# A change to a kernel

A Trainium2 kernel in Tile for eight cores. Each change is traced through the code before it is run; then its result is given, and at the end why.

## The inputs

From the reference program:

~~~python
kernel_name = 'mk_macaron_d1_jaxref_r4_767e16'
_drawn_inputs = setup_float32
def setup_float32(seed: int=0):
    np.random.seed(seed)
    _w = jnp.asarray
    def _L0_attn_setup():
        import jax, jax.numpy as jnp
        import numpy as np
        EMBED = 256
        HEADS = 16
        key = jax.random.key(0)
        ks = jax.random.split(key, 6)
        N, S = (1, 1024)
        half = EMBED // 2
        x = jax.random.normal(ks[0], (N, S, EMBED), dtype=jnp.float32)
        Wq = jax.random.normal(ks[1], (half, half), dtype=jnp.float32) * 0.02
        Wk = jax.random.normal(ks[2], (half, half), dtype=jnp.float32) * 0.02
        Wv = jax.random.normal(ks[3], (half, half), dtype=jnp.float32) * 0.02
        Wo = jax.random.normal(ks[4], (EMBED, half), dtype=jnp.float32) * 0.02
        bo = jnp.zeros((EMBED,), dtype=jnp.float32)
        return {'x': x, 'Wq': Wq, 'Wk': Wk, 'Wv': Wv, 'Wo': Wo, 'bo': bo}
    _L0_attn_in = _L0_attn_setup()
    def _L0_ffn_setup():
        import jax, jax.numpy as jnp
        import numpy as np
        B, N, D = (4, 512, 256)
        SPARSITY = 0.01
        key = jax.random.key(0)
        k1, k2, k3 = jax.random.split(key, 3)
        x = jax.random.normal(k1, (B, N, D), dtype=jnp.float32)
        spatial = jax.random.normal(k2, (D, D), dtype=jnp.float32) * 0.02
        freq = jnp.fft.fft(spatial, axis=-1)
        k = int(D * SPARSITY)
        mag = jnp.abs(freq)
        kth = jax.lax.top_k(mag, k)[0][:, -1:]
        w_sparse = jnp.where(mag >= kth, freq, 0.0 + 0j)
        bias = jax.random.normal(k3, (D,), dtype=jnp.float32) * 0.01
        return {'x': x, 'w_freq_real': jnp.real(w_sparse).astype(jnp.float32), 'w_freq_imag': jnp.imag(w_sparse).astype(jnp.float32), 'bias': bias}
    _L0_ffn_in = _L0_ffn_setup()
    _d = {'L0_attn_x': _L0_attn_in['x'], 'L0_attn_Wq': _L0_attn_in['Wq'], 'L0_attn_Wk': _L0_attn_in['Wk'], 'L0_attn_Wv': _L0_attn_in['Wv'], 'L0_attn_Wo': _L0_attn_in['Wo'], 'L0_attn_bo': _L0_attn_in['bo'], 'L0_ffn_w_freq_real': _L0_ffn_in['w_freq_real'], 'L0_ffn_w_freq_imag': _L0_ffn_in['w_freq_imag'], 'L0_ffn_bias': _L0_ffn_in['bias']}
    _x0 = _d['L0_attn_x']
    _d['L0_attn_x'] = jax.random.normal(jax.random.fold_in(jax.random.key(0), 1), (8, 512, 256), dtype=_x0.dtype)
    del _x0
    return _d
def setup_float32(seed=0):
    import zlib
    import numpy as np
    out = dict(_drawn_inputs(seed))
    spreads = {'L0_attn_bo': (0.0, 0.1)}
    factors = {'L0_attn_Wq': 8.0,
     'L0_attn_Wk': 8.0,
     'L0_attn_Wv': 8.0,
     'L0_attn_Wo': 8.0,
     'L0_ffn_bias': 6.884}
    for name, (base, spread) in spreads.items():
        noise = np.random.default_rng([zlib.crc32(name.encode()), seed]).standard_normal(out[name].shape)
        drawn = base * np.exp(spread * noise) if base else spread * noise
        out[name] = jnp.asarray(drawn.astype(out[name].dtype))
    for name, factor in factors.items():
        out[name] = (out[name] * factor).astype(out[name].dtype)
    return out
def setup_inputs():
    return {k: jnp.asarray(v).astype(jnp.bfloat16) for k, v in setup_float32(0).items()}
~~~

## The kernel

This version passes the check below. Lines that stand in the diff are not repeated here, as marked.

~~~python
import numpy as np
import ml_dtypes
import concourse.bass as bass
import concourse.tile as tile
from concourse import mybir
BF = mybir.dt.bfloat16
F32 = mybir.dt.float32
ALU = mybir.AluOpType
ACTF = mybir.ActivationFunctionType
# ... lines 10 to 285 stand in the diff
~~~

## The check

Each version is built for the chip and then run in the instruction-level simulator with its race detector on. The run must end, and the outputs must be finite and agree with the reference within bounds. A version can fail by a data race, a semaphore race, a deadlock, NaN or inf, wrong values, a read of memory that it has not written, or a refusal by the build. The simulator fills memory that was never written with NaN and refuses most reads of bytes that still belong to an earlier tile. Tile gives a tile its slot at its first write; tiles of one tag take their slots in the order in which the code first writes them, while other ready work may be reordered; a deadlock over slots is found when the kernel is built. The race detector takes semaphore waits and drains, with what follows from them, as order. Queue order serves between TensorE's matmuls and transposes, except in the row-tile case below; on another engine it does not order a compute instruction's write after an earlier compute instruction's read, whatever the distance. It also counts as data races, when nothing orders them, two engines on one PSUM bank and 32-partition quadrant, reads included; two matmuls from different row tiles of one tiling mode into one bank and quadrant; and two Pool instructions in which different Q7 cores both read or both write the same 16 partitions, the cores being counted from each operand's start partition. A wait on an engine's compute instruction covers its earlier compute instructions. Most reads of SBUF or PSUM bytes last written under another tensor's name are refused, padding included.

## Change 1, to the kernel above

~~~diff
--- before.py
+++ after.py
@@ -10,276 +10,384 @@
 PSUM = bass.MemoryType.PSUM
 S, D, HD = 512, 256, 128
 EPS = 1e-5
+BANK = 2048
 def input_shard_spec():
     return {"L0_attn_x": (("core_a", "core_b", "hbm"), None, None)}
 def _dft_table():
     n = np.arange(256)
     th = 2.0 * np.pi * ((n[:, None] * n[None, :]) % 256) / 256.0
     c, s = np.cos(th), np.sin(th)
-    return np.concatenate([s, c, -s], axis=1).astype(ml_dtypes.bfloat16)
+    c1 = c.copy()
+    c1[0, :] = 0.0
+    first = np.concatenate([c1[:128], s[:128]], axis=1)
+    second = np.concatenate([c[128:], s[128:]], axis=1)
+    return np.concatenate([first, second, c[:128]], axis=1).astype(ml_dtypes.bfloat16)
 def _small_table():
-    ident = np.eye(128)
     p = np.arange(128)
-    head_mask = ((p[:, None] % 32) // 8 == np.arange(4)[None, :]).astype(np.float64)
-    pad = np.zeros((128, 4))
-    return np.concatenate([ident, head_mask, pad], axis=1).astype(ml_dtypes.bfloat16)
+    diags = [np.diag(((p % 32) // 8 == j).astype(np.float64)) for j in range(4)]
+    rows = np.zeros((128, 128))
+    rows[0, :] = 0.5
+    rows[1, :] = 1.0
+    return np.concatenate([np.eye(128)] + diags + [rows], axis=1).astype(ml_dtypes.bfloat16)
 def kernel(tc, ins, outs):
     nc = tc.nc
     x_in, out = ins["L0_attn_x"], outs[0]
     dft = nc.inline_tensor(_dft_table(), "dft_table")
     small = nc.inline_tensor(_small_table(), "small_table")
-    blocks = [(0, 256), (256, 128), (384, 128)]
     groups = [list(range(8))]
+    ET = mybir.EngineType
     with (
         tc.sbuf_pool(name="const", bufs=1) as cp,
         tc.sbuf_pool(name="work", bufs=1) as wp,
-        tc.sbuf_pool(name="ptiles", bufs=8) as pp,
+        tc.sbuf_pool(name="ptiles", bufs=12) as pp,
+        tc.sbuf_pool(name="tail", bufs=2) as tp,
+        tc.tile_pool(name="psum", bufs=1, space=PSUM) as ps,
+        tc.manual_schedule(engines={ET.PE, ET.Activation, ET.DVE, ET.Pool}),
     ):
+        def bank(name, b, shape, dtype=F32):
+            return ps.tile(shape, dtype, name=name, offset=b * BANK)
         nc.scalar.preload_act_table_set("natural_log_exp_and_others")
-        xs = cp.tile([128, 4, D], BF, name="xs")
+        cs = cp.tile([128, 1280], BF, name="cs")
+        wr = cp.tile([128, 2, D], BF, name="wr")
+        wi = cp.tile([128, 2, D], BF, name="wi")
+        xs = [cp.tile([128, 2, D], BF, name=f"xs{h}") for h in range(2)]
+        sm = cp.tile([128, 768], BF, name="sm")
         xv = x_in[0].rearrange("(t p) d -> p t d", p=128)
-        nc.sync.dma_start(out=xs[:, 0:2, :], in_=xv[:, 0:2, :])
-        wri = cp.tile([128, 2, 2, D], BF, name="wri")
-        nc.scalar.dma_start(out=wri[:, :, 0, :], in_=ins["L0_ffn_w_freq_real"].rearrange("(t p) o -> p t o", p=128))
-        nc.scalar.dma_start(out=wri[:, :, 1, :], in_=ins["L0_ffn_w_freq_imag"].rearrange("(t p) o -> p t o", p=128))
-        cs = cp.tile([128, 2, 768], BF, name="cs")
-        dv = dft.rearrange("(t p) c -> p t c", p=128)
-        nc.sync.dma_start(out=cs[:, 0, :], in_=dv[:, 0, :])
-        nc.scalar.dma_start(out=cs[:, 1, :], in_=dv[:, 1, :])
-        nc.sync.dma_start(out=xs[:, 2:4, :], in_=xv[:, 2:4, :])
-        sm = cp.tile([128, 136], BF, name="sm")
-        nc.gpsimd.dma_start(out=sm[:], in_=small[:, :])
-        ident = sm[:, 0:128]
+        nc.sync.dma_start(out=cs[:, 0:512], in_=dft[:, 0:512])
+        nc.scalar.dma_start(out=wr[:], in_=ins["L0_ffn_w_freq_real"].rearrange("(t p) o -> p t o", p=128))
+        nc.sync.dma_start(out=wi[:], in_=ins["L0_ffn_w_freq_imag"].rearrange("(t p) o -> p t o", p=128))
+        nc.scalar.dma_start(out=cs[:, 512:1024], in_=dft[:, 512:1024])
+        nc.sync.dma_start(out=xs[0][:], in_=xv[:, 0:2, :])
+        nc.scalar.dma_start(out=xs[1][:], in_=xv[:, 2:4, :])
+        nc.sync.dma_start(out=sm[:], in_=small[:, :])
+        nc.scalar.dma_start(out=cs[:, 1024:1280], in_=dft[:, 1024:1280])
+        rows = cp.tile([2, D], BF, name="rows")
+        nc.gpsimd.dma_start(out=rows[0:1, :], in_=ins["L0_ffn_bias"][None, :])
+        nc.gpsimd.dma_start(out=rows[1:2, :], in_=ins["L0_attn_bo"][None, :])
         wqkv = cp.tile([128, 3, HD], BF, name="wqkv")
         for i, n in enumerate(["L0_attn_Wq", "L0_attn_Wk", "L0_attn_Wv"]):
             nc.gpsimd.dma_start(out=wqkv[:, i, :], in_=ins[n][:, :])
         wo = cp.tile([128, 2, HD], BF, name="wo")
         nc.sync.dma_start(out=wo[:], in_=ins["L0_attn_Wo"].rearrange("(t p) h -> p t h", p=128))
-        bias_b = cp.tile([128, 2, D], BF, name="bias_b")
-        nc.sync.dma_start(out=bias_b[:, 0, :], in_=ins["L0_ffn_bias"][None, :].to_broadcast((128, D)))
-        nc.sync.dma_start(out=bias_b[:, 1, :], in_=ins["L0_attn_bo"][None, :].to_broadcast((128, D)))
+        bias_b = cp.tile([128, D], BF, name="bias_b")
+        nc.sync.dma_start(out=bias_b[:], in_=ins["L0_ffn_bias"][None, :].to_broadcast((128, D)))
+        bo_b = cp.tile([128, D], BF, name="bo_b")
+        nc.sync.dma_start(out=bo_b[:], in_=ins["L0_attn_bo"][None, :].to_broadcast((128, D)))
+        ident = sm[:, 0:128]
+        diags = sm[:, 128:640]
+        consts = sm[0:2, 640:768]
+        warm = cp.tile([128, 512], BF, name="warm")
+        nc.vector.memset(warm[:], 0.0)
         eps_t = cp.tile([128, 1], F32, name="eps_t")
         nc.vector.memset(eps_t[:], EPS)
+        nhalf = cp.tile([128, 1], F32, name="nhalf")
+        nc.vector.memset(nhalf[:], -0.5)
         vm = cp.tile([128, 4, 4, HD], BF, name="vm")
-        nc.gpsimd.memset(vm[:], 0.0)
         om = cp.tile([128, 4, HD], BF, name="om")
-        nc.gpsimd.memset(om[:], 0.0)
+        nc.vector.memset(vm[:], 0.0)
+        nc.vector.memset(om[:], 0.0)
         for j in range(4):
-            nc.gpsimd.memset(om[:, j, :].rearrange("p (c e) -> p c e", e=32)[:, :, 8 * j : 8 * j + 8], 1.0)
-        hm = cp.tile([128, 4], F32, name="hm")
-        nc.vector.tensor_copy(out=hm[:], in_=sm[:, 128:132])
-        nc.vector.memset(wri[0:1, 0, :, :], 0.0)
+            nc.vector.memset(om[:, j, :].rearrange("p (c e) -> p c e", e=32)[:, :, 8 * j : 8 * j + 8], 1.0)
         hb = cp.tile([128, D], F32, name="hb")
-        nc.gpsimd.tensor_scalar(out=hb[:], in0=bias_b[:, 0, :], scalar1=0.5, scalar2=0.0, op0=ALU.mult, op1=ALU.add)
-        xhb = wp.tile([128, 4, D], F32, name="xhb")
-        z1 = wp.tile([128, 4, D], BF, name="z1")
-        z1t = wp.tile([128, 2, S], BF, name="z1t")
-        mm_w = wp.tile([128, 2, D], BF, name="mm_w")
+        z1 = [wp.tile([128, D], BF, name=f"z1_{t}") for t in range(4)]
+        z1t = [wp.tile([128, 2, 256], BF, name=f"z1t{h}") for h in range(2)]
+        mm_w = [wp.tile([128, D], BF, name=f"mm_w{i}") for i in range(2)]
         womat = wp.tile([128, 2 * D], BF, name="womat")
-        wqkvt = wp.tile([128, 3, HD], BF, name="wqkvt")
-        at = wp.tile([128, 2, 512], BF, name="at")
-        x1 = wp.tile([128, 4, D], F32, name="x1")
-        x1b = wp.tile([128, 4, D], F32, name="x1b")
-        x1c = wp.tile([128, 4, D], BF, name="x1c")
+        wqm = wp.tile([128, 512], BF, name="wqm")
+        wkvt = wp.tile([128, 2, HD], BF, name="wkvt")
+        win = wp.tile([128, 2, D], BF, name="win")
+        at = [wp.tile([128, 512], BF, name=f"at{i}") for i in range(2)]
+        x1c = [wp.tile([128, D], BF, name=f"x1c{t}") for t in range(4)]
         x1ct = wp.tile([128, 2, S], BF, name="x1ct")
-        z2 = wp.tile([128, 4, HD], BF, name="z2")
-        z2t = wp.tile([128, S], BF, name="z2t")
-        qt = wp.tile([128, S], BF, name="qt")
-        ktm = wp.tile([128, 4, S], BF, name="ktm")
-        st1 = wp.tile([128, 4, 6], F32, name="st1")
-        mv1 = wp.tile([128, 4, 2], F32, name="mv1")
-        rs1 = wp.tile([128, 4, 1], F32, name="rs1")
-        st2 = wp.tile([128, 4, 6], F32, name="st2")
-        mv2 = wp.tile([128, 4, 2], F32, name="mv2")
-        rs2 = wp.tile([128, 4, 1], F32, name="rs2")
-        def rstd(dst, mv):
-            nc.scalar.activation(dst, mv, ACTF.Ln, bias=eps_t[:])
-            nc.scalar.activation(dst, dst, ACTF.Exp, scale=-0.5)
-        with tc.tile_pool(name="ps_pro", bufs=1, space=PSUM) as ps:
-            for t in range(4):
-                nc.vector.bn_stats(out=st1[:, t, :], in_=xs[:, t, :])
-                nc.vector.bn_aggr(out=mv1[:, t, :], in_=st1[:, t, :])
-                rstd(rs1[:, t, :], mv1[:, t, 1:2])
-                nc.vector.tensor_scalar(
-                    out=z1[:, t, :], in0=xs[:, t, :], scalar1=mv1[:, t, 0:1], scalar2=rs1[:, t, :],
-                    op0=ALU.subtract, op1=ALU.mult,
-                )
-                nc.gpsimd.tensor_add(out=xhb[:, t, :], in0=xs[:, t, :], in1=hb[:])
+        z2 = [wp.tile([128, HD], BF, name=f"z2_{t}") for t in range(4)]
+        z2t = [wp.tile([128, n], BF, name=f"z2t_{i}") for i, n in enumerate((128, 128, 256))]
+        kt_s = [wp.tile([128, n], BF, name=f"kt_{i}") for i, n in enumerate((128, 128, 256))]
+        qm = [wp.tile([128, 4, 128], BF, name=f"qm{b}") for b in range(4)]
+        mv1 = [wp.tile([128, 2, 2], F32, name=f"mv1_{h}") for h in range(2)]
+        rs1 = [wp.tile([128, 2], F32, name=f"rs1_{h}") for h in range(2)]
+        mv2 = [wp.tile([128, 2], F32, name=f"mv2_{t}") for t in range(4)]
+        rs2 = [wp.tile([128, 1], F32, name=f"rs2_{t}") for t in range(4)]
+        def z2t_of(t):
+            return z2t[t][:] if t < 2 else z2t[2][:, (t - 2) * 128 : (t - 1) * 128]
+        def k_of(t):
+            return kt_s[t][:] if t < 2 else kt_s[2][:, (t - 2) * 128 : (t - 1) * 128]
+        def rstd(dst, var, on_act=True):
+            if on_act:
+                nc.scalar.activation(dst, var, ACTF.Ln, bias=eps_t[:])
+                nc.scalar.activation(dst, dst, ACTF.Exp, scale=-0.5)
+            else:
+                nc.gpsimd.tensor_scalar(out=dst, in0=var, scalar1=EPS, scalar2=1.0, op0=ALU.add, op1=ALU.mult)
+                nc.gpsimd.tensor_tensor(out=dst, in0=dst, in1=nhalf[:], op=ALU.pow)
+        def stats(dst, src, name):
+            st = wp.tile([128, 6], F32, name=name)
+            nc.vector.bn_stats(out=st[:], in_=src)
+            return lambda: nc.vector.bn_aggr(out=dst, in_=st[:])
+        def xhat(t):
+            h, n = divmod(t, 2)
+            nc.vector.tensor_scalar(
+                out=z1[t][:], in0=xs[h][:, n, :], scalar1=mv1[h][:, n, 0:1], scalar2=rs1[h][:, n : n + 1],
+                op0=ALU.subtract, op1=ALU.mult,
+            )
+        def mm(out_, lhsT, rhs, start, stop, **kw):
+            nc.tensor.matmul(out_, lhsT=lhsT, rhs=rhs, start=start, stop=stop, skip_group_check=True, **kw)
+        wps = bank("wps", 0, [128, 512])
+        for _ in range(5):
+            mm(wps[:], warm[:, 0:128], warm[:], True, True)
+        nc.vector.tensor_scalar(out=win[:], in0=wi[:], scalar1=-1.0, scalar2=None, op0=ALU.mult)
+        pa = [bank(f"pa{i}", i, [128, 512]) for i in range(2)]
+        for kt in range(2):
+            c0 = 512 * kt
             for ot in range(2):
-                pa = ps.tile([128, 512], F32, name="pa", tag="pa", bufs=2)
+                mm(pa[ot][:], wr[:, kt, ot * 128 : ot * 128 + 128], cs[:, c0 : c0 + 512], kt == 0, False)
+            for ot in range(2):
                 osl = slice(ot * 128, ot * 128 + 128)
-                for n, (kt, ri) in enumerate([(0, 0), (0, 1), (1, 0), (1, 1)]):
-                    rhs = cs[:, kt, 256:768] if ri == 0 else cs[:, kt, 0:512]
-                    nc.tensor.matmul(pa[:], lhsT=wri[:, kt, ri, osl], rhs=rhs, start=n == 0, stop=n == 3)
-                nc.scalar.copy(out=at[:, ot, 0:256], in_=pa[:, 0:256])
-                nc.vector.tensor_copy(out=at[:, ot, 256:512], in_=pa[:, 256:512])
-            pm = ps.tile([128, 2, D], F32, name="pm")
+                mm(pa[ot][:, 0:256], wi[:, kt, osl], cs[:, c0 + 256 : c0 + 512], False, kt == 1)
+                mm(pa[ot][:, 256:512], win[:, kt, osl], cs[:, c0 : c0 + 256], False, kt == 1)
+        ag = [stats(mv1[0][:, n, :], xs[0][:, n, :], f"st1_{n}") for n in range(2)]
+        ag[0]()
+        ag[1]()
+        rstd(rs1[0][:], mv1[0][:, :, 1])
+        ag2 = stats(mv1[1][:, 0, :], xs[1][:, 0, :], "st1_2")
+        xhat(0)
+        xhat(1)
+        ag3 = stats(mv1[1][:, 1, :], xs[1][:, 1, :], "st1_3")
+        ag2()
+        ag3()
+        rstd(rs1[1][:], mv1[1][:, :, 1])
+        nc.scalar.copy(out=at[0][:], in_=pa[0][:])
+        nc.scalar.copy(out=at[1][:], in_=pa[1][:])
+        def z1_transpose(h):
+            pt = bank(f"pt{h}", 3, [128, 4, 128], BF)
+            for n in range(2):
+                for dt in range(2):
+                    nc.tensor.transpose(pt[:, 2 * dt + n, :], z1[2 * h + n][:, dt * 128 : dt * 128 + 128], ident)
+            nc.scalar.copy(out=z1t[h][:], in_=pt[:].rearrange("p (d n) f -> p d (n f)", d=2))
+        z1_transpose(0)
+        pm = [bank(f"pm{i}", 4 + i, [128, D]) for i in range(2)]
+        for n, (ot, ri) in enumerate([(0, 1), (0, 0), (1, 1), (1, 0)]):
             for jt in range(2):
-                for n, (ot, ri) in enumerate([(0, 0), (0, 1), (1, 0), (1, 1)]):
-                    lo = ri * 256 + jt * 128
-                    rhs = cs[:, ot, 512:768] if ri == 1 else cs[:, ot, 256:512]
-                    nc.tensor.matmul(
-                        pm[:, jt, :], lhsT=at[:, ot, lo : lo + 128], rhs=rhs,
-                        start=n == 0 and jt == 0, stop=n == 3, skip_group_check=True,
-                    )
-            nc.scalar.mul(out=mm_w[:, 0, :], in_=pm[:, 0, :], mul=0.5 / 256)
+                lo = ri * 256 + jt * 128
+                if ri == 1:
+                    rhs = cs[:, 512 * ot + 256 : 512 * ot + 512]
+                else:
+                    rhs = cs[:, 1024:1280] if ot == 0 else cs[:, 512:768]
+                mm(pm[jt][:], at[ot][:, lo : lo + 128], rhs, n == 0, n == 3)
+        xhat(2)
+        nc.scalar.mul(out=mm_w[0][:], in_=pm[0][:], mul=0.5 / 256)
+        nc.vector.tensor_scalar(out=mm_w[1][:], in0=pm[1][:], scalar1=0.5 / 256, scalar2=None, op0=ALU.mult)
+        xhat(3)
+        x1t = [bank("x1_0", 6, [128, D]), bank("x1_1", 7, [128, D]), bank("x1_23", 4, [128, 2, D])]
+        x1 = [x1t[0][:], x1t[1][:], x1t[2][:, 0, :], x1t[2][:, 1, :]]
+        def x1_pre(t, dst, with_bo, start):
+            h, n = divmod(t, 2)
+            mm(dst, ident, xs[h][:, n, :], start, False)
+            r = 2 if with_bo else 1
+            mm(dst, consts[0:r, :], rows[0:r, :], False, False)
+        def x1_main(t, dst, stop):
+            h, n = divmod(t, 2)
+            for dt in range(2):
+                mm(dst, z1t[h][:, dt, n * 128 : n * 128 + 128], mm_w[dt][:], False, stop and dt == 1)
+        pwq = bank("pwq", 0, [128, 512])
+        mm(pwq[:], wqkv[:, 0, :], diags, True, True)
+        pw = bank("pw", 2, [128, 512], BF)
+        for i in range(2):
+            nc.tensor.transpose(pw[:, i * 128 : i * 128 + 128], wqkv[:, 1 + i, :], ident)
+        for i in range(2):
+            nc.tensor.transpose(pw[:, 256 + i * 128 : 384 + i * 128], wo[:, i, :], ident)
+        for t in range(2):
+            x1_pre(t, x1[t], False, True)
+        for t in range(2):
+            x1_main(t, x1[t], True)
+        nc.scalar.copy(out=wqm[:], in_=pwq[:])
+        z1_transpose(1)
+        for t in (2, 3):
+            x1_pre(t, x1[t], False, t == 2)
+        for t in (2, 3):
+            x1_main(t, x1[t], True)
+        def ln2(t):
+            a = stats(mv2[t][:], x1[t], f"st2_{t}")
+            a()
+            rstd(rs2[t][:], mv2[t][:, 1:2], t < 2)
+        def z2_of(t):
             nc.vector.tensor_scalar(
-                out=mm_w[:, 1, :], in0=pm[:, 1, :], scalar1=0.5 / 256, scalar2=None, op0=ALU.mult
+                out=z2[t][:], in0=x1[t][:, 0:HD], scalar1=mv2[t][:, 0:1], scalar2=rs2[t][:],
+                op0=ALU.subtract, op1=ALU.mult,
             )
-            for t in range(4):
-                pt = ps.tile([128, 2, 128], BF, name="pt", tag="pt", bufs=2)
-                for dt in range(2):
-                    nc.tensor.transpose(pt[:, dt, :], z1[:, t, dt * 128 : dt * 128 + 128], ident)
-                nc.vector.tensor_copy(out=z1t[:, :, t * 128 : t * 128 + 128], in_=pt[:])
-            pw = ps.tile([128, 5, 128], BF, name="pw")
-            for i in range(3):
-                nc.tensor.transpose(pw[:, i, :], wqkv[:, i, :], ident)
-            for i in range(2):
-                nc.tensor.transpose(pw[:, 3 + i, :], wo[:, i, :], ident)
-            nc.scalar.copy(out=wqkvt[:], in_=pw[:, 0:3, :])
-            nc.scalar.copy(out=womat[:, 0:256], in_=pw[:, 3:5, :].rearrange("p a b -> p (a b)"))
-            pz = ps.tile([128, 4, HD], BF, name="pz")
-            for t in range(4):
-                pf = ps.tile([128, D], F32, name="pf", tag="pa", bufs=2)
-                for dt in range(2):
-                    nc.tensor.matmul(
-                        pf[:], lhsT=z1t[:, dt, t * 128 : t * 128 + 128], rhs=mm_w[:, dt, :], start=dt == 0, stop=dt == 1
-                    )
-                nc.vector.tensor_add(out=x1[:, t, :], in0=pf[:], in1=xhb[:, t, :])
-                nc.vector.bn_stats(out=st2[:, t, :], in_=x1[:, t, :])
-                nc.vector.bn_aggr(out=mv2[:, t, :], in_=st2[:, t, :])
-                rstd(rs2[:, t, :], mv2[:, t, 1:2])
-                nc.vector.tensor_scalar(
-                    out=z2[:, t, :], in0=x1[:, t, 0:HD], scalar1=mv2[:, t, 0:1], scalar2=rs2[:, t, :],
-                    op0=ALU.subtract, op1=ALU.mult,
-                )
-                nc.tensor.transpose(pz[:, t, :], z2[:, t, :], ident)
-                nc.scalar.copy(out=z2t[:, t * 128 : t * 128 + 128], in_=pz[:, t, :])
-            pq = ps.tile([128, S], F32, name="pq", tag="pa", bufs=2)
-            nc.tensor.matmul(pq[:], lhsT=wqkvt[:, 0, :], rhs=z2t[:], start=True, stop=True)
-            nc.scalar.copy(out=qt[:], in_=pq[:])
-            pk = ps.tile([128, S], F32, name="pk", tag="pa", bufs=2)
-            nc.tensor.matmul(pk[:], lhsT=wqkvt[:, 1, :], rhs=z2t[:], start=True, stop=True)
+        ln2(0)
+        ln2(1)
+        z2_of(0)
+        z2_of(1)
+        nc.scalar.copy(out=wkvt[:], in_=pw[:, 0:256].rearrange("p (a b) -> p a b", a=2))
+        ln2(2)
+        def z2_transpose(b, tiles):
+            pz = bank(f"pz{tiles[0]}", b, [128, len(tiles), 128], BF)
+            for n, t in enumerate(tiles):
+                nc.tensor.transpose(pz[:, n, :], z2[t][:], ident)
+            return pz
+        pz = z2_transpose(0, [0])
+        nc.scalar.copy(out=z2t[0][:], in_=pz[:, 0, :])
+        pq = [bank(f"pq0_{i}", 1 + i, [128, 2, 128]) for i in range(2)]
+        pk = bank("pk0", 3, [128, 128])
+        for i in range(2):
+            for j in range(2):
+                jj = 2 * i + j
+                mm(pq[i][:, j, :], wqm[:, jj * 128 : jj * 128 + 128], z2t[0][:], j == 0, True)
+            if i == 0:
+                mm(pk[:], wkvt[:, 0, :], z2t[0][:], True, True)
+        nc.vector.tensor_copy(out=qm[0][:, 0:2, :], in_=pq[0][:])
+        nc.scalar.copy(out=kt_s[0][:], in_=pk[:])
+        nc.scalar.copy(out=qm[0][:, 2:4, :], in_=pq[1][:])
+        blocks = [(0, 128), (128, 128), (256, 128), (384, 128)]
+        units = [(b, kt, ip) for b in range(4) for kt in range(4) for ip in range(2)]
+        slots = [0, 1, 0, 1, 0, 1] + [(2, 0, 1)[i % 3] for i in range(26)]
+        pts = {}
+        def emit_e(u):
+            if u >= len(units):
+                return
+            b, kt, ip = units[u]
+            e = bank(f"e{u}", 2 * slots[u], [128, 2, 512])
+            for a in range(2):
+                rsl = slice(32 * (2 * ip + a), 32 * (2 * ip + a) + 32)
+                mm(e[:, a, :], k_of(kt)[rsl, :], qm[b][rsl, :, :].rearrange("p j q -> p (j q)"), True, True)
+            p = pp.tile([128, 2, 512], BF, name="p", tag="p")
+            nc.scalar.activation(p[:], e[:], ACTF.Exp, scale=0.25)
+            pts[u] = p
+        def emit_av(n, od):
+            b, kt, _ = units[2 * n]
+            p = (pts.pop(2 * n), pts.pop(2 * n + 1))
             for j in range(4):
-                nc.vector.tensor_scalar(
-                    out=ktm[:, j, :], in0=pk[:], scalar1=hm[:, j : j + 1], scalar2=None, op0=ALU.mult
-                )
-            pv = ps.tile([128, 4, HD], F32, name="pv", tag="pm")
-            for kt in range(4):
-                nc.tensor.matmul(
-                    pv[:, kt, :], lhsT=z2t[:, kt * 128 : kt * 128 + 128], rhs=wqkvt[:, 2, :],
-                    start=kt == 0, stop=True, skip_group_check=True,
-                )
+                for kind in range(2):
+                    for i in range(4):
+                        csl = slice(32 * i, 32 * i + 32)
+                        lhsT = vm[:, j, kt, csl] if kind == 0 else om[:, j, csl]
+                        mm(
+                            od[csl, kind, :], lhsT, p[i // 2][:, i % 2, j * 128 : j * 128 + 128],
+                            kt == 0 and j == 0 and kind == 0, True, tile_position=(0, 32 * i),
+                        )
+        emit_e(0)
+        emit_e(1)
+        pz = z2_transpose(5, [1])
+        nc.vector.tensor_copy(out=z2t[1][:], in_=pz[:, 0, :])
+        ln2(3)
+        pk = bank("pk1", 5, [128, 128])
+        mm(pk[:], wkvt[:, 0, :], z2t[1][:], True, True)
+        nc.vector.tensor_copy(out=kt_s[1][:], in_=pk[:])
+        z2_of(2)
+        z2_of(3)
+        pz = z2_transpose(5, [2, 3])
+        emit_e(2)
+        nc.vector.tensor_copy(out=z2t[2][:], in_=pz[:].rearrange("p a b -> p (a b)"))
+        def evac_v(t0, pv):
             for j in range(4):
                 nc.vector.tensor_copy(
-                    out=vm[:, j, :, :].rearrange("p t (c e) -> p (t c) e", e=32)[:, :, 8 * j : 8 * j + 8],
+                    out=vm[:, j, t0 : t0 + 2, :].rearrange("p t (c e) -> p (t c) e", e=32)[:, :, 8 * j : 8 * j + 8],
                     in_=pv[:].rearrange("p t (c e) -> p (t c) e", e=32)[:, :, 8 * j : 8 * j + 8],
                 )
-            pwm = ps.tile([128, D], F32, name="pwm", tag="pw")
+        def value(t0, b):
+            pv = bank(f"pv{t0}", b, [128, 2, HD])
+            for n in range(2):
+                mm(pv[:, n, :], z2t_of(t0 + n), wkvt[:, 1, :], n == 0, True)
+            return pv
+        def centred(t):
+            nc.vector.scalar_tensor_tensor(
+                out=x1c[t][:], in0=x1[t], scalar=mv2[t][:, 0:1], in1=bo_b[:], op0=ALU.subtract, op1=ALU.add
+            )
+        def queries(b, bk):
+            pq_ = bank(f"pq{b}", bk, [128, 4, 128])
+            for j in range(4):
+                mm(pq_[:, j, :], wqm[:, j * 128 : j * 128 + 128], z2t_of(b), j == 0, True)
+            nc.vector.tensor_copy(out=qm[b][:], in_=pq_[:])
+        pk = bank("pk23", 5, [128, 256])
+        mm(pk[:], wkvt[:, 0, :], z2t[2][:], True, True)
+        nc.vector.tensor_copy(out=kt_s[2][:], in_=pk[:])
+        emit_e(3)
+        pv = value(0, 5)
+        evac_v(0, pv)
+        centred(0)
+        centred(1)
+        emit_e(4)
+        pv = value(2, 5)
+        evac_v(2, pv)
+        centred(2)
+        centred(3)
+        def transposed_wo():
+            nc.vector.tensor_copy(out=womat[:, 0:256], in_=pw[:, 256:512])
+        def wo_m():
+            pwm = bank("pwm", 7, [128, D])
             for et in range(2):
-                nc.tensor.matmul(pwm[:], lhsT=wo[:, et, :], rhs=mm_w[:, et, :], start=et == 0, stop=et == 1)
+                mm(pwm[:], wo[:, et, :], mm_w[et][:], et == 0, et == 1)
             nc.vector.tensor_copy(out=womat[:, 256:512], in_=pwm[:])
-        with (
-            tc.tile_pool(name="ps_e", bufs=3, space=PSUM) as pe,
-            tc.tile_pool(name="ps_o", bufs=1, space=PSUM) as po,
-            tc.tile_pool(name="ps_m", bufs=1, space=PSUM) as pmisc,
-            tc.sbuf_pool(name="tail", bufs=2) as tp,
-        ):
+        def x1c_transpose(dt):
+            pc = bank(f"pc{dt}", 7, [128, S], BF)
             for t in range(4):
-                nc.gpsimd.tensor_add(out=x1b[:, t, :], in0=x1[:, t, :], in1=bias_b[:, 1, :])
-                nc.vector.tensor_scalar(
-                    out=x1c[:, t, :], in0=x1b[:, t, :], scalar1=mv2[:, t, 0:1], scalar2=None, op0=ALU.subtract
-                )
+                nc.tensor.transpose(pc[:, t * 128 : t * 128 + 128], x1c[t][:, dt * 128 : dt * 128 + 128], ident)
+            nc.vector.tensor_copy(out=x1ct[:, dt, :], in_=pc[:])
+        def norm(b, od):
+            src_d, src_o = od[:, 1, :], od[:, 0, :]
+            if b < 3:
+                ods = tp.tile([128, 2, 128], F32, name="ods", tag="ods")
+                nc.vector.tensor_copy(out=ods[:], in_=od[:])
+                src_d, src_o = ods[:, 1, :], ods[:, 0, :]
+            rd = tp.tile([128, 128], F32, name="rd", tag="rd")
+            nc.vector.reciprocal(out=rd[:], in_=src_d)
+            att = tp.tile([128, 128], BF, name="att", tag="att")
+            nc.vector.tensor_mul(out=att[:], in0=src_o, in1=rd[:])
+            return att
+        pxs = {}
+        def finish_pre(t):
+            px = bank(f"px{t}", 7, [128, 2, D])
+            x1_pre(t, px[:, 0, :], True, True)
+            x1_main(t, px[:, 0, :], False)
             for dt in range(2):
-                pc = pmisc.tile([128, S], BF, name="pc", tag="misc")
-                for t in range(4):
-                    nc.tensor.transpose(pc[:, t * 128 : t * 128 + 128], x1c[:, t, dt * 128 : dt * 128 + 128], ident)
-                nc.vector.tensor_copy(out=x1ct[:, dt, :], in_=pc[:])
-            for b, (q0, qn) in enumerate(blocks):
-                nk = 512 // qn
-                od = po.tile([128, 2, 256], F32, name="od", tag="od")
-                units = []
-                for j in range(4):
-                    for kg in range(4 // nk):
-                        for ip in range(2):
-                            units.append((j, kg, ip))
-                nav = [0]
-                def emit_e(u):
-                    j, kg, ip = u
-                    e = pe.tile([128, 2, 512], F32, name="e", tag="e")
-                    for k2 in range(nk):
-                        kt = kg * nk + k2
-                        for a in range(2):
-                            i = 2 * ip + a
-                            nc.tensor.matmul(
-                                e[:, a, k2 * qn : k2 * qn + qn],
-                                lhsT=ktm[32 * i : 32 * i + 32, j, kt * 128 : kt * 128 + 128],
-                                rhs=qt[32 * i : 32 * i + 32, q0 : q0 + qn],
-                                start=k2 == 0, stop=True, skip_group_check=True,
-                            )
-                    p = pp.tile([128, 2, 512], BF, name="p", tag="p")
-                    nc.scalar.activation(p[:], e[:], ACTF.Exp, scale=0.25)
-                    return p
-                def emit_av(u, p):
-                    j, kg, ip = u
-                    for k2 in range(nk):
-                        kt = kg * nk + k2
-                        first = j == 0 and kg == 0 and k2 == 0
-                        for a in range(2):
-                            i = 2 * ip + a
-                            csl = slice(32 * i, 32 * i + 32)
-                            nc.tensor.matmul(
-                                od[csl, 0, 0:qn], lhsT=vm[:, j, kt, csl], rhs=p[:, a, k2 * qn : k2 * qn + qn],
-                                start=first, stop=True, skip_group_check=True, tile_position=(0, 32 * i),
-                            )
-                            nc.tensor.matmul(
-                                od[csl, 1, 0:qn], lhsT=om[:, j, csl], rhs=p[:, a, k2 * qn : k2 * qn + qn],
-                                start=False, stop=True, skip_group_check=True, tile_position=(0, 32 * i),
-                            )
-                prev = None
-                for u in units:
-                    p = emit_e(u)
-                    if prev is not None:
-                        emit_av(*prev)
-                    prev = (u, p)
-                emit_av(*prev)
-                rd = tp.tile([128, 256], F32, name="rd", tag="rd")
-                nc.vector.reciprocal(out=rd[:, 0:qn], in_=od[:, 1, 0:qn])
-                att = tp.tile([128, 256], BF, name="att", tag="att")
-                nc.vector.tensor_mul(out=att[:, 0:qn], in0=od[:, 0, 0:qn], in1=rd[:, 0:qn])
-                for tt in range(qn // 128):
-                    t = q0 // 128 + tt
-                    px = pmisc.tile([128, 2, D], F32, name="px", tag="misc")
-                    for dt in range(2):
-                        nc.tensor.matmul(
-                            px[:, 1, :], lhsT=x1ct[:, dt, t * 128 : t * 128 + 128], rhs=mm_w[:, dt, :],
-                            start=dt == 0, stop=False, skip_group_check=True,
-                        )
-                    nc.tensor.matmul(
-                        px[:].rearrange("p a b -> p (a b)"), lhsT=att[:, tt * 128 : tt * 128 + 128], rhs=womat[:],
-                        start=False, stop=True, skip_group_check=True,
-                    )
-                    x2 = tp.tile([128, D], F32, name="x2", tag="x2")
-                    nc.vector.tensor_add(out=x2[:], in0=px[:, 0, :], in1=x1b[:, t, :])
-                    st3 = tp.tile([128, 6], F32, name="st3", tag="st3")
-                    mv3 = tp.tile([128, 2], F32, name="mv3", tag="mv3")
-                    rs3 = tp.tile([128, 1], F32, name="rs3", tag="rs3")
-                    nc.vector.bn_stats(out=st3[:], in_=x2[:])
-                    nc.vector.bn_aggr(out=mv3[:], in_=st3[:])
-                    rstd(rs3[:], mv3[:, 1:2])
-                    x2h = tp.tile([128, D], F32, name="x2h", tag="x2h")
-                    nc.vector.tensor_add(out=x2h[:], in0=x2[:], in1=hb[:])
-                    ob = wp.tile([128, D], BF, name=f"ob{t}")
-                    nc.vector.scalar_tensor_tensor(
-                        out=ob[:], in0=px[:, 1, :], scalar=rs3[:], in1=x2h[:], op0=ALU.mult, op1=ALU.add
-                    )
-                    ev = wp.tile([128, 8, D], BF, name=f"ev{t}")
-                    with tc.collective(replica_groups=groups, shared_outs=[ev[:]], sems=1) as cc:
-                        (recv,) = cc.sems
-                        inc = cc.remote_dma_broadcast_einops(
-                            ev[:], ob[:], remote_sem=recv, repeat="R p f -> S p R f"
-                        )
-                        cc.wait_inc(recv, inc, acquire=[ev[:]])
-                    nc.sync.dma_start(
-                        out=out[:, t * 128 : t * 128 + 128, :].rearrange("r p d -> p r d"), in_=ev[:]
-                    )
+                mm(px[:, 1, :], x1ct[:, dt, t * 128 : t * 128 + 128], mm_w[dt][:], False, False)
+            pxs[t] = px
+        def finish(t, att):
+            px = pxs.pop(t)
+            mm(px[:].rearrange("p a b -> p (a b)"), att[:], womat[:], False, True)
+            st3 = tp.tile([128, 6], F32, name="st3", tag="st3")
+            mv3 = tp.tile([128, 2], F32, name="mv3", tag="mv3")
+            rs3 = tp.tile([128, 1], F32, name="rs3", tag="rs3")
+            x2h = tp.tile([128, D], F32, name="x2h", tag="x2h")
+            ob = wp.tile([128, D], BF, name=f"ob{t}")
+            nc.vector.bn_stats(out=st3[:], in_=px[:, 0, :])
+            nc.vector.bn_aggr(out=mv3[:], in_=st3[:])
+            rstd(rs3[:], mv3[:, 1:2], t == 3)
+            nc.vector.tensor_add(out=x2h[:], in0=px[:, 0, :], in1=hb[:])
+            nc.vector.scalar_tensor_tensor(
+                out=ob[:], in0=px[:, 1, :], scalar=rs3[:], in1=x2h[:], op0=ALU.mult, op1=ALU.add
+            )
+            ev = wp.tile([128, 8, D], BF, name=f"ev{t}")
+            with tc.collective(replica_groups=groups, shared_outs=[ev[:]], sems=1) as cc:
+                (recv,) = cc.sems
+                inc = cc.remote_dma_broadcast_einops(ev[:], ob[:], remote_sem=recv, repeat="R p f -> S p R f")
+                cc.wait_inc(recv, inc, acquire=[ev[:]])
+            nc.sync.dma_start(out=out[:, t * 128 : t * 128 + 128, :].rearrange("r p d -> p r d"), in_=ev[:])
+        od = None
+        att = None
+        for n in range(16):
+            b, kt, _ = units[2 * n]
+            emit_e(2 * n + 3) if n else None
+            emit_e(2 * n + 4) if n else None
+            if kt == 0:
+                od = bank(f"od{b}", 6, [128, 2, 128])
+            emit_av(n, od)
+            if n == 0:
+                queries(1, 7)
+                transposed_wo()
+                nc.gpsimd.tensor_scalar(out=hb[:], in0=bias_b[:], scalar1=0.5, scalar2=0.0, op0=ALU.mult, op1=ALU.add)
+            elif n == 1:
+                wo_m()
+            elif n == 2:
+                x1c_transpose(0)
+            elif n == 3:
+                x1c_transpose(1)
+            elif n in (4, 8):
+                queries(n // 4 + 1, 7)
+            if n in (5, 9, 12):
+                finish_pre((n - 1) // 4 - 1 if n < 12 else 2)
+            if n in (6, 10, 13):
+                finish(n // 4 - 1, att)
+            if kt == 3:
+                att = norm(b, od)
+        finish_pre(3)
+        finish(3, att)
~~~

### Trace

1. Hunks in order.
 - Tables: `dft_table` becomes 128 by 1280, with row 0 of the first cosine zeroed. `small_table` becomes 128 by 768: identity, four diagonals, a row block.
 - Pools: one PSUM pool with fixed offsets through `bank(name, b, ...)`, `ptiles` bufs=12, and `manual_schedule` over PE, Activation, DVE and Pool.
 - Prologue: `wps`, `pa0/1`, `pt0/1`, `pm0/1`, `pwq`, `pw` and the `x1` tiles.
 - First block: `pz`, `pq`, `pk`, `e`, `pv`, with masks moved from K to Q (`qm`).
 - Tail: `od`, `pc`, `pwm`, `px`, one collective per row tile.

2. Tables. `first` is 256 wide and `second` is 256 wide, followed by `c[:128]`. That makes 640 columns, with `first` spanning only 0 to 255 if each holds two 128-row blocks. But `c1[:128]` has shape 128 by 256, and so does `s[:128]`. Concatenating on axis 1 therefore gives 512 columns each, and 512 + 512 + 256 = 1280, matching `cs`. `small` is 128 + 512 + 128 = 768, matching `sm`.

3. Zeroed row. The old kernel cleared `wri[0:1, 0, :, :]`, thereby dropping frequency 0. The new one has `c1[0, :] = 0.0`, and row 0 of `s` is already zero, so frequency 0 still contributes nothing to `pa`. The second transform uses `cs[:, 1024:1280]` for the unmodified cosine when `ot == 0`. The sign on the imaginary part moves to `win`. For `ri == 0` the result is Wr·c + Wi·s. For `ri == 1` it is Wr·s − Wi·c, the negative of the old imaginary result, now multiplied by `s` instead of `-s`. The product is unchanged.

4. Residual row. `consts` holds 0.5 in row 0 and 1.0 in row 1; `rows` holds the FFN bias and `bo`. With `r = 1`, x1 gains 0.5·bias, as `xhb` did. With `r = 2` it also gains `bo`. The operands start at partition 0, so the contraction rows agree.

5. Zero regions. `pq[i]` starts only at `j == 0`, later columns find clear bits and overwrite. `x1_23` has `start` only for t = 2, and t = 3 writes disjoint columns. In `px`, `x1_pre(..., True, True)` clears the bank and the second half follows with start False. In `od`, the first value matmul on each 32-partition quadrant clears it, while `kind == 1` uses other columns. The Trainium skill's page on PSUM allows exactly this form: one `first_mm` per bank and quadrant, other groups on disjoint columns.

6. `e` slots. The list has 6 + 26 = 32 entries for 32 units. Units 0 to 5 alternate banks 0,1 and 2,3. Unit 6 takes slot 2, banks 4,5. Trip n = 1 emits units 5 and 6, and `x1_23` in bank 4 was last read by `centred(2)` and `centred(3)` before that. `pv2` in bank 5 was drained by `evac_v(2, pv)`. That handover is sound.

7. Banks 6 and 7. `od0` takes bank 6 after `centred(0)`. `pq1` takes bank 7 after `centred(1)`. `pwm`, `pc0`, `pc1`, `pq2` and `px0` follow at n = 1, 2, 3, 4 and 5. `finish` at n = 6, 10 and 13 drains each `px` before the next tile in bank 7. The last, `px3`, comes after trip 15. `od` for b < 3 is copied to `ods`, and b = 3 has no successor.

8. Bank 2. The lines are `pw = bank("pw", 2, [128, 512], BF)`, with bytes 0 to 1023 of bank 2. Its first half is read by `nc.scalar.copy(out=wkvt[:], in_=pw[:, 0:256]...)`. Its second half, the transposed `wo`, is read only inside `transposed_wo()`: `nc.vector.tensor_copy(out=womat[:, 0:256], in_=pw[:, 256:512])`. When is that called? At `n == 0` of the main loop, after `emit_av(0, od)` and `queries(1, 7)`.

9. What takes bank 2 before that call? `pq = [bank(f"pq0_{i}", 1 + i, [128, 2, 128]) ...]` puts `pq0_1` in bank 2, also 1024 bytes from the bank's start. Then `e1`, slot 1, takes banks 2 and 3, and `e3` takes them again. All are written before trip n = 0. Thus `pw` is still live, by one later reader, when `pq0_1` is first written. Could another line copy those columns earlier? No other line writes `womat[:, 0:256]`, and none reads `pw[:, 256:512]`.

10. The consequence for slots. A tile's release depends on all its accessors, and the tile that overlaps it takes its place at its first write, after that release. So the first `pq0_1` matmul on PE requires the DVE copy in `transposed_wo()`. The engines are under `manual_schedule`, so the order of each is the code's.

11. The cycle by hand. PE stops at `mm(pq[1][:, 0, :], ...)`. DVE can do `nc.vector.tensor_copy(out=qm[0][:, 0:2, :], in_=pq[0][:])`, since `pq0_0` is complete. Its next copy, `out=z2t[1][:], in_=pz[:, 0, :]`, needs the PE transpose into bank 5, which follows `pq0_1` on PE. DVE therefore cannot reach `transposed_wo()`, many instructions later and behind `queries(1, 7)`. PE waits on DVE and DVE on PE. ACT is stuck too: `qm[0][:, 2:4, :]` reads `pq0_1`.

12. Could the placement skip the wait? Then the read at n = 0 would meet bytes written as `pq0_1` and `e` under other names, which the simulator refuses. That is a second way to fail, from the same place, if release is not awaited for tiles with an offset.

13. Remaining places. `rows` and `nhalf` are written before use. The Pool operations read SBUF only, so none touches PSUM. `p` has 12 buffers; at trip n units up to 2n + 4 are emitted before `emit_av(n)` frees a pair, at most five live. `ods`, `rd` and `att` have two buffers with `att` consumed within three trips.

14. Weighing. Arithmetic, zero regions and the other banks hold. The certain fault is bank 2: `pw` keeps a reader at n = 0 while `pq0_1`, `e1` and `e3` occupy its bytes earlier. With release required before reuse and the order fixed, the forecast is a deadlock over slots found at the build; a refused read of the overwritten `pw` is the less likely form.

Verdict before the run: it deadlocks (chance of passing: 5 in 100).

### Result

The version deadlocked.

~~~text
concourse.bass_interp.DeadlockException: Deadlock detected!
Tile pq0_1_315 (needed by I-320, InstMatmult from kernel.py::132) is waiting for a slot of tag 'offset=4096 bytes=2048 bufs=1 align_bytes=32' of pool 'psum' (bufs=1); all of that tag's slots are held by pw_265.
If the tiles on a line above must be live at the same time, raise bufs= for their tag or give some of them another tag.
If tiles on the same bytes must be live at the same time, give one of them other bytes, for example with offset= or a larger ring window.
Core 0, ins I-321, InstMatmult from kernel.py::132 deadlocked waiting for instruction I-320, InstMatmult from kernel.py::132 to start in instruction I-321
Core 0, ins I-324, InstTensorCopy from kernel.py::239 deadlocked waiting for instruction I-320, InstMatmult from kernel.py::132 to complete in instruction I-324
Core 0, ins I-324, InstTensorCopy from kernel.py::239 deadlocked waiting for instruction I-321, InstMatmult from kernel.py::132 to complete in instruction I-324
Core 0, ins I-326, InstMatmult from kernel.py::132 deadlocked waiting for instruction I-324, InstTensorCopy from kernel.py::239 to complete in instruction I-326
Core 0, ins I-326, InstMatmult from kernel.py::132 deadlocked waiting for instruction I-321, InstMatmult from kernel.py::132 to start in instruction I-326
Core 0, ins I-327, InstMatmult from kernel.py::132 deadlocked waiting for instruction I-324, InstTensorCopy from kernel.py::239 to complete in instruction I-327
Core 0, ins I-329, InstActivation from kernel.py::253 deadlocked waiting for instruction I-326, InstMatmult from kernel.py::132 to complete in instruction I-329
Core 0, ins I-329, InstActivation from kernel.py::253 deadlocked waiting for instruction I-327, InstMatmult from kernel.py::132 to complete in instruction I-329
Core 0, ins I-329, InstActivation from kernel.py::253 deadlocked waiting for instruction I-324, InstTensorCopy from /op
~~~

## Trying a fix

Steps 8 to 11 found it: I-320 is the first `pq0_1` matmul, refused offset 4096 while `pw_265` awaits `transposed_wo()`. I-324, line 239, is the stuck `qm[0][:, 2:4, :]` copy; the message is cut after it. The repair can read `pw[:, 256:512]` before `pq0_1`.

~~~diff
--- before.py
+++ after.py
@@ -220,4 +220,5 @@
         nc.scalar.copy(out=wkvt[:], in_=pw[:, 0:256].rearrange("p (a b) -> p a b", a=2))
         ln2(2)
+        nc.vector.tensor_copy(out=womat[:, 0:256], in_=pw[:, 256:512])
         def z2_transpose(b, tiles):
             pz = bank(f"pz{tiles[0]}", b, [128, len(tiles), 128], BF)
@@ -311,6 +312,4 @@
         centred(2)
         centred(3)
-        def transposed_wo():
-            nc.vector.tensor_copy(out=womat[:, 0:256], in_=pw[:, 256:512])
         def wo_m():
             pwm = bank("pwm", 7, [128, D])
@@ -374,5 +373,4 @@
             if n == 0:
                 queries(1, 7)
-                transposed_wo()
                 nc.gpsimd.tensor_scalar(out=hb[:], in0=bias_b[:], scalar1=0.5, scalar2=0.0, op0=ALU.mult, op1=ALU.add)
             elif n == 1:
~~~

The copy now depends only on earlier instructions, so both readers of `pw` finish before `pq0_1`, `e1` and `e3`. `womat` is its own tile and needs no extra space. In every other bank the last reader stands before the next tile's first write. The remaining risk is a fault hidden behind this build stop, such as a race among row tiles, the Pool power or the collectives; the recount found none. Chance of passing: 86 in 100.

The patched version passed the check.

The run confirms that reading `pw[:, 256:512]` before `pq0_1` ends the deadlock and that no second fault hid behind it in this check; the patched version was not run on a chip. The patch cures the fault. It gives up the late place of the copy: `pq0_1` now waits for it on DVE. By the same reasoning ACT, beside the `wkvt` copy, would also do; that place was not run. All three hunks were tested only together.

## Why change 1 failed

The rule comes from the check's text and the message: a tile gets its slot at its first write, and the holder must be released first. So every reader of the holder has to stand where it can finish without anything that depends on that first write.

Before the change both `nc.scalar.copy` reads of `pw` stood directly after its transposes. They came before `pwm`, the next tile of tag `"pw"`, was first written.

On a chip. The build stops while the instructions are being ordered, so no program exists and nothing reaches a chip.

The trace in hindsight. The forecast was right. Steps 8 to 11 decided it and hold.

Step 2 is false in "`first` is 256 wide and `second` is 256 wide" and in "makes 640 columns, with `first` spanning only 0 to 255": each half is 512 columns, 1280 in all, as that step then recounts. Step 13 is right: just before `emit_av(n, od)` the live units are at most 2n to 2n + 4, which is five.

The result settles step 12: release was awaited, so no overwritten `pw` was read.

To carry over. When PSUM tiles get fixed banks under a manual schedule, find each tile's last reader on every engine. Check that it precedes, on its engine, anything that depends on the next tile's first write to that bank, and that it does not itself wait for such a thing.
